# A change to a kernel

A Trainium2 kernel in raw Bass. Each change is traced through the code before it is run; then its result is given, and at the end why.

## The inputs

From the reference program:

~~~python
kernel_name = 'mk_flamingo_gated_d2_seqx_r2_a54e1a'
~~~

The reference program's inputs, by name, type and shape:

~~~text
x: float32 [8, 224, 512]
ctx_1024: float32 [8, 750, 512]
mask_BxSxS2_bf1: bool [8, 224, 750]
g_xattn: float32 [2]
g_ffn: float32 [2]
L0_xattn_Wq: float32 [512, 512]
L0_xattn_Wk: float32 [512, 512]
L0_xattn_Wv: float32 [512, 512]
L0_xattn_Wo: float32 [512, 512]
L0_ffn_w1: float32 [2048, 512]
L0_ffn_conv_w: float32 [2048, 1, 3]
L0_ffn_conv_b: float32 [2048]
L0_ffn_w2: float32 [512, 2048]
L1_xattn_Wq: float32 [512, 512]
L1_xattn_Wkv: float32 [512, 1024]
L1_xattn_Wo: float32 [512, 512]
L1_ffn_w_gate: float32 [1408, 512]
L1_ffn_w_up: float32 [1408, 512]
L1_ffn_w_down: float32 [512, 1408]
~~~

## The kernel

This version passes the check below. Parts that the changes do not touch are left out, as marked.

~~~python
from contextlib import ExitStack
import concourse.bass as bass
from concourse import mybir
F32 = mybir.dt.float32
BF16 = mybir.dt.bfloat16
I32 = mybir.dt.int32
U8 = mybir.dt.uint8
ALU = mybir.AluOpType
ACT = mybir.ActivationFunctionType
AX = mybir.AxisListType
P = 128
B, S, D, M = 8, 224, 512, 750
HALF = S // 2
KC = D // P
# ... lines 15 to 20 left out
class Chain:
    def __init__(self, eng, sem):
        self.eng, self.sem, self.base, self.k = eng, sem, 0, 0
    def link(self, ins):
        ins.then_inc(self.sem, 1)
        self.k += 1
        self.eng.wait_ge(self.sem, self.base + self.k)
    def enter_loop(self, i, per_turn):
        self.before = self.base + self.k
        self.per_turn = per_turn
        self.base, self.k = i * per_turn + self.before, 0
    def leave_loop(self, turns):
        assert self.k == self.per_turn, ("links in a turn", self.k)
        self.base, self.k = self.before + turns * self.per_turn, 0
def inverse_root(link, v, y, t):
# ... lines 36 to 39 left out
    for _ in range(3):
# ... lines 41 to 48 left out
class Item:
    def __init__(self, index, parity, last=None):
        self.index, self.parity, self.number = index, parity, last
    def __add__(self, n):
        if self.number is not None:
            return Item(self.index + n, (self.parity + n) % 2, self.number + n)
        return Item(self.index + n, (self.parity + n) % 2)
    def __eq__(self, other):
        return self.number is not None and self.number == other.number
    def exists(self):
        return self.number is None or 0 <= self.number < B
def cross_attention(nc, tag, x_in, x_out, ctx_t, weights, gate, masks, H):
    DK = D // H
    HC = H // KC
    G = HC // 2
    GROUPS = H // G
    VW = 2 * DK + 1
    scale = float(DK) ** -0.5
    stacked = DK == 32
    H2 = H // 2
    def quarter_units(q, b):
        kq = b + 1 if q < 3 else b + 2
        cc = (q + 1) % KC
        units = []
        if q == 3 and (b + 2).exists():
            units += [("X", 0, b + 2), ("X", 1, b + 2)]
        maxima = []
        if q == 2 and (b + 1).exists():
            maxima = [("M", 0, b + 1)]
        if q == 0 and b.exists() and b.number != 0 and stacked:
            maxima = [("M", 1, b)]
        chunk = [("K", (cc, 0), kq), ("K", (cc, 1), kq), ("Q", cc, kq)] if kq.exists() else []
        if q == 1 and (b + -1).exists():
            units += [("OT", 0, b + -1), ("OT", 1, b + -1)] + chunk + [("OP", 0, b + -1), ("OP", 1, b + -1)]
        else:
            units += chunk[:1] + maxima + chunk[1:] if stacked else maxima + chunk
        if (b + 1).exists():
            turn = ((0, 1, 2), (3,), (4, 5), ()) if stacked else ((0, 1), (2,), (3, 4, 5), ())
            units += [("V", j, b + 1) for j in turn[q]]
        return units
    def last_unit(q, b):
        return [("M", 1, b + 1)] if q == 3 and (b + 1).exists() and not stacked else []
    def slots_of(q, b):
        units = quarter_units(q, b)
        use = (2, 0) if len(units) <= 2 * HC else (2, 0, 1, 3)
        open_slots = sorted(4 * j + k for j in range(HC) for k in use)
        slots = [[] for _ in range(4 * HC)]
        at = [open_slots[i * len(open_slots) // len(units)] for i in range(len(units))]
        if q == 0 and not stacked and units and units[-1][0] == "V":
            at = [0, 1, 3, 6, 7][5 - len(units):]
        if units and units[0][0] == "OT" and not stacked:
            at[:2] = [0, 1]
        for slot, u in zip(at, units):
            slots[slot].append(u)
        return slots
    def prologue_steps(b):
        steps = [("X", 0, b), ("X", 1, b)]
        for cc in range(KC):
            steps += [("K", (cc, 0), b), ("K", (cc, 1), b), ("Q", cc, b)]
        for h in range(H):
            steps += [("heads", h, b)]
            steps += [("V", j, b) for j in range(NJ) if j * H // NJ == h]
            if h in (H2, H2 + 1):
                steps += [("X", h - H2, b + 1)]
            if h == H2 + 1:
                steps += [("M", 0, b)]
        return steps + [("M", 1, b), ("K", (0, 0), b + 1), ("K", (0, 1), b + 1), ("Q", 0, b + 1)]
    with ExitStack() as ctx:
        def sb(name, shape, dt):
# ... lines 118 to 125 stand in the diff
        k_tmp = sb("k_tmp", [P, 2, 2, M], BF16)
        q_tmp = sb("q_tmp", [P, 2, 2, S], BF16)
        k_st = sb("k_st", [P, 2, 16 * M], BF16)
        q_st = sb("q_st", [P, 2, 16 * S], BF16)
        v_st = sb("v_st", [P, 2, NJ, H, VW], BF16)
        p32 = sb("p32", [P, 2, NJ * S], F32)
# ... lines 132 to 134 left out
        xnT = sb("xnT", [P, 2, KC, S], BF16)
# ... lines 136 to 139 left out
        nm = sb("nm", [HALF, 2, H], F32)
        m_parts = sb("m_parts", [H2, 2, 3, S], BF16)
        o32 = sb("o32", [P, 2 if stacked else 1, 2, D], F32)
        o_lo = sb("o_lo", [P, 2, G, DK], F32)
        o_rec = sb("o_rec", [P, 2, G], F32)
        oT = sb("oT", [P, 2, KC, S], BF16)
# ... lines 146 to 149 left out
        if masks:
            ident_b = sb("ident_b", [P, P], BF16)
            carrier = sb("carrier", [P, 2], F32)
            mask8 = sb("mask8", [HALF, 2, M], U8)
            maskT8 = sb("maskT8", [MC, NJ, S], U8)
            mask_b = sb("mask_b", [HALF, 2, 2, M], BF16)
# ... lines 156 to 162 left out
        def fresh_queries(bank, k):
            t = bank.rearrange("p (c s) -> p c s", c=KC)
            return t[:, :, 0 if k == 0 else 2 * P - S:P]
        def maxima_banks(b, h, s):
            return (sm, psum[:, 0:2, :], psum[:, 2:4, :])[(2 * h + s) % 3] if b.number == 0 else sm
        w_in = [sem(f"w_in{n}") for n in range(4)]
        g_in, ctx_in, x_in_s, xres_in = sem("g_in"), sem("ctx_in"), sem("x_in"), sem("xres_in")
# ... lines 170 to 175 stand in the diff
        ctx_hi, ctx_split = sem("ctx_hi"), sem("ctx_split")
        xn_ready = sem("xn_ready")
        unit_mm, unit_hi, unit_done = sem("unit_mm"), sem("unit_hi"), sem("unit_done")
        st_ready, exp_done, phi_done, plo_done, pv_done = (
            sem("st_ready"), sem("exp_done"), sem("phi_done"), sem("plo_done"), sem("pv_done"))
        moments, roots = sem("moments"), sem("roots")
        sm_ready, sm_done, o_done = sem("sm_ready"), sem("sm_done"), sem("o_done")
# ... lines 183 to 189 stand in the diff
        class Units:
            def __init__(self, per_row=UBODY):
                self.base, self.k, self.per_row, self.start = 0, 0, per_row, 0
            def next(self):
                self.k += 1
                return self.base + self.k
            def bank(self):
                return banks[:, (self.start + self.k) % 2, :]
            def enter_loop(self, i):
                self.before = self.base + self.k
                self.base, self.k, self.start = self.before + i * (2 * self.per_row), 0, self.before
            def leave_loop(self):
                assert self.k == 2 * self.per_row, (self.k, self.per_row)
                self.base, self.k = self.before + PAIRS * 2 * self.per_row, 0
# ... lines 204 to 223 left out
        def k_stack(par, h, rows):
            return k_st[0:rows, par, h * M:(h + 1) * M]
        def q_stack(par, h, rows):
            return q_st[0:rows, par, h * S:(h + 1) * S]
# ... lines 228 to 233 left out
        block = ctx.enter_context(nc.Block())
        @block.sync
        def _(sp):
            def load_weights():
                for n in range(4):
                    stage = k_st[:, n // 2, :].bitcast(F32)[:, (n % 2) * KC * D:(n % 2 + 1) * KC * D]
                    sp.dma_start(stage.rearrange("p (c n) -> p c n", c=KC),
                                 weights[n].rearrange("(c p) n -> p c n", p=P)).then_inc(w_in[n], 16)
            sp.dma_start(g_sb[:, :], gate.partition_broadcast(P)).then_inc(g_in, 16)
            units = Units()
            def value(v):
                return v if isinstance(v, int) else sp.snap(v)
            def settle():
                sp.sem_inc(sp_steps, 1)
            def load_ctx(b, kh):
                at = 0 if b.number == 0 else value(b.index)
                if not (b.number == 0 and kh == 0):
                    sp.wait_ge(ctx_split, value(b.index * 2 + kh))
                    settle()
                sp.dma_start(c32[:, :, :], ctx_t[bass.ds(at, 1), :, :, kh * MK:(kh + 1) * MK].rearrange(
                    "o p c m -> p (o c) m")).then_inc(ctx_in, 16)
            def load_x(b):
                if b.number == 0:
                    at = 0
                else:
                    at = value(b.index)
                    sp.wait_ge(xn_ready, at)
                    settle()
                sp.dma_start(xin[:, :, :], x_in[bass.ds(at, 1), :, :, :].rearrange(
                    "o s p d -> p (o s) d")).then_inc(x_in_s, 16)
            def load_masks(b):
                if not masks:
                    return
                if b.number == 0:
                    at = 0
                else:
                    at, turned = value(b.index), value(b.index * 2)
# ... lines 271 to 276 left out
            def load_residual(b):
                at, sent = value(b.index), value(b.index * 32 + 1)
                sp.wait_ge(out_sent, sent)
                settle()
                sp.dma_start(xo[:, :, :], x_in[bass.ds(at, 1), :, :, :].rearrange(
                    "o s p d -> p (o s) d")).then_inc(xres_in, 16)
            def store(b, s, n_done):
                at, n_done = value(b.index), value(n_done)
                sp.wait_ge(unit_done, n_done)
# ... lines 286 to 302 stand in the diff
                    c0 = (0 if stacked else 8) + g * H2
                    dst = q_st[m_row + part:m_row + part + 1, b.parity, c0 * S:(c0 + H2) * S]
                    sp.dma_start(dst.rearrange("o (h s) -> o h s", h=H2),
                                 m_parts[:, g, part, :]).then_inc(m_in[g], 16)
            def after_unit(unit):
# ... lines 308 to 316 stand in the diff
                    store(b, k, n)
            def prologue(b):
                load_x(b + 1)
                load_ctx(b + 1, 0)
                for step in prologue_steps(b):
                    if step[0] == "heads":
                        if step[1] == 0:
                            load_masks(b + 1)
                        continue
                    if step == ("M", 1, b):
                        load_ctx(b + 1, 1)
                    after_unit(step)
            def quarter(q, b):
                if q == 2 and (b + 2).exists():
# ... lines 331 to 343 stand in the diff
            load_ctx(row, 0)
            load_weights()
            load_ctx(row, 1)
            load_masks(row)
            sp.wait_ge(w_hi, 4)
            sp.wait_ge(w_lo, 4)
            def enter(i):
                units.enter_loop(i)
            def leave():
                units.leave_loop()
# ... lines 354 to 356 left out
        def _(pool):
            chain = Chain(pool, pool_own)
            chain.link(nc.gpsimd.memset(ident[:, :], 0.0))
            nc.gpsimd.affine_select(out=ident[:, :], in_=ident[:, :], compare_op=ALU.not_equal, fill=1.0, base=0,
# ... lines 361 to 364 left out
            nc.gpsimd.memset(v_st[:, :, :, :, DK:DK + 1], 1.0).then_inc(preset, 1)
            def row_roots(b):
                v, y, t, half_v, eps, minus_half, three_halves = (root[:, k, :] for k in range(7))
                pool.wait_ge(moments, b.index + 1)
                if b.number != 0:
# ... lines 370 to 385 left out
            ones = k_st[m_row:m_row + 3, :, 0:16 * M] if stacked else k_st[m_row:m_row + 3, :, 8 * M:16 * M]
# ... lines 387 to 393 left out
            def quarter(q, b):
                if b.exists():
                    for h in range(q * HC, (q + 1) * HC):
                        if h == 2 * HC + HC // 2 and (b + 2).exists():
                            row_roots(b + 2)
                        hd = b.index * H + h
                        pool.wait_ge(phi_done, hd + 1)
                        if not (b.number == 0 and h < 2):
# ... lines 402 to 406 left out
        def _(act):
            units = Units()
            act.wait_ge(g_in, 16)
            nc.scalar.activation(tg[:, :], g_sb[:, :], ACT.Tanh).then_inc(gate_ready, 1)
            def split_weights():
                for n in range(4):
                    act.wait_ge(w_in[n], 16)
                    stage = k_st[:, n // 2, :].bitcast(F32)[:, (n % 2) * KC * D:(n % 2 + 1) * KC * D]
                    nc.scalar.activation(w_sb[:, n, 0, :, :].rearrange("p c n -> p (c n)"), stage,
                                         ACT.Copy).then_inc(w_hi, 1)
            def split_ctx(b, kh, after):
                if after is not None:
                    act.wait_ge(unit_mm, after)
                act.wait_ge(ctx_in, (b.index * 2 + kh + 1) * 16)
                nc.scalar.activation(chl[:, 0, :, kh * MK:(kh + 1) * MK], c32[:, :, :], ACT.Copy).then_inc(ctx_hi, 1)
            def mask_bias(b):
                if masks:
                    act.wait_ge(mask_in, (b.index + 1) * 16)
                    if b.number is None or b.number >= 2:
                        act.wait_ge(sm_done, (b.index - 1) * (2 * H))
                    nc.scalar.activation(mask_b[:, b.parity, :, :], mask8[:, :, :], ACT.Copy, scale=MASKED,
                                         bias=-MASKED).then_inc(mask_ready, 1)
            def mask_bias_t(b):
                if masks:
                    act.wait_ge(maskT_in, (b.index + 1) * 16)
                    if b.number is None or b.number >= 2:
                        act.wait_ge(st_ready, b.index * H)
                    nc.scalar.activation(maskT_b[:, b.parity, :, :], maskT8[:, :, :], ACT.Copy, scale=MASKED,
# ... lines 435 to 441 stand in the diff
                if kind == "OP":
                    return
                act.wait_ge(unit_mm, n)
                if kind == "K":
                    cc, kh = k
                    if b.number is None or b.number > 0 or cc >= 2:
                        moved = b.index + 1 if cc >= 2 else b.index
                        act.wait_ge(st_in[(cc - 2) % KC], moved * (N_ST_DMA * 16))
                    ins = nc.scalar.activation(k_tmp[:, cc % 2, 0, kh * MK:(kh + 1) * MK], bank[:, 0:MK], ACT.Copy)
                elif kind == "Q":
                    ins = nc.scalar.activation(q_tmp[:, k % 2, 0, :], bank[:, 0:S], ACT.Copy)
                elif kind == "V":
                    if k == 0 and (b.number is None or b.number >= 2):
                        act.wait_ge(pv_done, (b.index - 1) * H)
                    ins = nc.scalar.activation(v_st[0:MC, b.parity, k, :, 0:DK],
                                               bank[0:MC, :].rearrange("p (h d) -> p h d", h=H), ACT.Copy)
                elif kind == "X":
                    ins = nc.scalar.activation(xnT[:, 0, :, k * HALF:(k + 1) * HALF],
                                               bank[:, 0:KC * HALF].rearrange("p (c s) -> p c s", c=KC), ACT.Copy)
                elif kind == "M":
                    if b.number is None or b.number > 0:
                        act.wait_ge(m_in[k], b.index * 48)
                    ins = nc.scalar.activation(m_parts[:, k, 0, :], bank[0:H2, 0:S], ACT.Copy)
                else:
                    ins = nc.scalar.activation(oT[:, 0, :, k * P:min(S, (k + 1) * P)], fresh_queries(bank, k), ACT.Copy)
                ins.then_inc(unit_hi, 1)
            def exponentials(b, h):
                hd = b.index * H + h
                par = h % 2
                act.wait_ge(st_ready, H + hd + 1)
                early = b.number == 0 and h < 2
# ... lines 473 to 476 left out
            def exponentials_hi(b, h):
                hd = b.index * H + h
                par = h % 2
                act.wait_ge(exp_done, hd + 1)
                if not (b.number == 0 and h < 2):
                    act.wait_ge(pv_done, hd - 1)
                nc.scalar.activation(p_hl[0:MC, par, 0, :], p32[0:MC, par, :], ACT.Copy).then_inc(phi_done, 1)
            def prologue(b):
                split_ctx(b, 0, None)
                split_weights()
                split_ctx(b, 1, None)
                for step in prologue_steps(b):
# ... lines 489 to 491 left out
                            mask_bias_t(b)
                        continue
                    if step == ("M", 1, b):
                        split_ctx(b + 1, 0, units.k)
                    unit_hi_part(step)
# ... lines 497 to 518 stand in the diff
                    unit_hi_part(unit)
            walk(act.Fori, quarter, prologue, units.enter_loop, units.leave_loop)
        @block.vector
        def _(dve):
            own = Chain(dve, dve_own)
            link = Linker(nc, own)
            units = Units()
            his = Units(UBODY - 2)
            def split_weights():
                for n in range(4):
                    dve.wait_ge(w_hi, n + 1)
                    stage = k_st[:, n // 2, :].bitcast(F32)[:, (n % 2) * KC * D:(n % 2 + 1) * KC * D]
# ... lines 531 to 543 left out
                                                  ALU.subtract, ALU.mult)
                ins.then_inc(xn_ready, 1)
            def split_ctx(b, kh):
                cols = slice(kh * MK, (kh + 1) * MK)
                dve.wait_ge(ctx_hi, b.index * 2 + kh + 1)
                nc.vector.tensor_tensor(chl[:, 1, :, cols], c32[:, :, :], chl[:, 0, :, cols],
# ... lines 550 to 556 stand in the diff
                if kind == "OP":
                    dve.wait_ge(unit_mm, n)
                    dve.wait_ge(xres_in, (b.index + 1) * 16)
                    nc.vector.scalar_tensor_tensor(xo[:, k, :], bank[0:HALF, :], tg[0:HALF, 0:1], xo[:, k, :],
                                                   ALU.mult, ALU.add).then_inc(unit_done, 1)
                    return
                dve.wait_ge(unit_hi, his.next())
                if kind == "K":
                    cc, kh = k
                    cols = slice(kh * MK, (kh + 1) * MK)
                    ins = nc.vector.tensor_tensor(k_tmp[:, cc % 2, 1, cols], bank[:, 0:MK],
                                                  k_tmp[:, cc % 2, 0, cols], ALU.subtract)
                elif kind == "Q":
                    ins = nc.vector.tensor_tensor(q_tmp[:, k % 2, 1, :], bank[:, 0:S], q_tmp[:, k % 2, 0, :],
                                                  ALU.subtract)
                elif kind == "V":
                    ins = nc.vector.tensor_tensor(v_st[0:MC, b.parity, k, :, DK + 1:VW],
                                                  bank[0:MC, :].rearrange("p (h d) -> p h d", h=H),
                                                  v_st[0:MC, b.parity, k, :, 0:DK], ALU.subtract)
                elif kind == "X":
                    cols = slice(k * HALF, (k + 1) * HALF)
                    ins = nc.vector.tensor_tensor(xnT[:, 1, :, cols],
                                                  bank[:, 0:KC * HALF].rearrange("p (c s) -> p c s", c=KC),
                                                  xnT[:, 0, :, cols], ALU.subtract)
                elif kind == "OT":
                    cols = slice(k * P, min(S, (k + 1) * P))
                    ins = nc.vector.tensor_tensor(oT[:, 1, :, cols], fresh_queries(bank, k), oT[:, 0, :, cols],
                                                  ALU.subtract)
                elif kind == "M":
                    rest = bank[0:H2, 0:S]
                    link(nc.vector.tensor_tensor(rest, rest, m_parts[:, k, 0, :], ALU.subtract))
                    link(nc.vector.tensor_copy(m_parts[:, k, 1, :], rest))
                    ins = nc.vector.tensor_tensor(m_parts[:, k, 2, :], rest, m_parts[:, k, 1, :], ALU.subtract)
                ins.then_inc(unit_done, 1)
            def maximum(b, h, s):
                dve.wait_ge(sm_ready, (b.index * H + h) * 2 + s + 1)
                out = nm[:, s, h:h + 1]
                sm_ = maxima_banks(b, h, s)
                if masks:
                    if h == 0 and s == 0:
                        dve.wait_ge(mask_ready, b.index * 2 + 1)
                    if b.number is None:
                        nc.vector.memset(carrier[:, s:s + 1], 0.0)
                    ins = nc.vector.tensor_tensor_reduce(
                        out=sm_[0:HALF, 0:2, 0:MK], in0=sm_[0:HALF, 0:2, 0:MK],
                        in1=mask_b[:, b.parity, s, :].rearrange("p (k m) -> p k m", k=2), scale=-1.0,
# ... lines 603 to 606 left out
            def outputs(b, g):
                dve.wait_ge(pv_done, b.index * H + (g + 1) * G)
                acc = ob[:, 0:2 * G * VW].rearrange("p (s g v) -> p s g v", s=2, g=G)
                link(nc.vector.tensor_copy(o_lo[:, :, :, :], acc[:, :, :, DK + 1:VW]))
                link(nc.vector.reciprocal(o_rec[:, :, :], acc[:, :, :, DK]))
                link(nc.vector.tensor_tensor(acc[:, :, :, 0:DK], acc[:, :, :, 0:DK], o_lo[:, :, :, :], ALU.add))
                dst = o32[:, b.parity if stacked else 0, :, g * G * DK:(g + 1) * G * DK].rearrange("p s (g d) -> p s g d", g=G)
                nc.vector.tensor_tensor(dst, acc[:, :, :, 0:DK], o_rec[:, :, :].unsqueeze(3).broadcast_to(
                    [P, 2, G, DK]), ALU.mult).then_inc(o_done, 1)
            def prologue(b):
                row_moments(b)
                normalise(b)
                split_ctx(b, 0)
                split_weights()
                split_ctx(b, 1)
                dve.wait_ge(gate_ready, 1)
                for step in prologue_steps(b):
                    if step == ("K", (0, 0), b):
                        row_moments(b + 1)
                        normalise(b + 1)
                    if step[0] == "heads":
                        for s in range(2):
                            maximum(b, step[1], s)
                        continue
                    if step == ("M", 1, b):
# ... lines 632 to 645 stand in the diff
                    if (b + 1).exists():
                        maximum(b + 1, h, 0)
                    if (h - 1) % G == 0:
                        row, done = (b, h - 2) if h >= 2 else (b + -1, H - 2 + h)
                        if row.exists():
                            outputs(row, done // G)
# ... lines 652 to 662 stand in the diff
                own.enter_loop(i, 2 * LINKS)
                units.enter_loop(i)
                his.enter_loop(i)
            def leave():
                own.leave_loop(PAIRS)
                units.leave_loop()
# ... lines 669 to 672 left out
        def _(pe):
            units = Units()
            pe.sem_inc(st_ready, H)
            pe.wait_ge(preset, 2)
            pe.wait_ge(w_lo, 4)
            def project(out, w_n, w_cols, moving, m_cols, moving_is_w=False):
                for c in range(KC):
                    for n, (a, t) in enumerate(SPLIT_TERMS):
# ... lines 681 to 684 left out
                        ins = nc.tensor.matmul(out, lhs, rhs, start=(c == 0 and n == 0),
                                               stop=(c == KC - 1 and n == 2))
                return ins
            def unit_products(unit):
                kind, k, b = unit
                n = units.next()
                bank = units.bank()
                if kind in ("K", "V"):
                    kh = k[1] if kind == "K" else k * 2 // NJ
                    pe.wait_ge(ctx_split, b.index * 2 + kh + 1)
                if kind == "X" and k == 0:
                    pe.wait_ge(xn_ready, b.index + 1)
                if kind == "OT" and k == 0:
                    pe.wait_ge(o_done, (b.index + 1) * GROUPS)
                if kind == "M":
                    pe.wait_ge(sm_done, (b.index * H + (k + 1) * H2) * 2)
                if kind == "OP" and k == 0:
# ... lines 702 to 704 left out
                if kind == "K":
                    cc, kh = k
                    ins = project(bank[:, 0:MK], 1, slice(cc * P, (cc + 1) * P), chl,
                                  slice(kh * MK, (kh + 1) * MK))
                elif kind == "Q":
                    ins = project(bank[:, 0:S], 0, slice(k * P, (k + 1) * P), xnT, slice(0, S))
                elif kind == "V":
                    ins = project(bank[0:MC, :], 2, slice(0, D), chl, slice(k * MC, (k + 1) * MC), True)
                elif kind == "OP":
                    ins = project(bank[0:HALF, :], 3, slice(0, D), oT, slice(k * HALF, (k + 1) * HALF), True)
                elif kind == "M":
# ... lines 716 to 718 left out
                elif kind == "X":
                    for c in range(KC):
                        ins = nc.tensor.transpose(bank[:, c * HALF:(c + 1) * HALF], xn[:, k, c * P:(c + 1) * P],
                                                  ident[0:HALF, 0:HALF])
                else:
                    t = o32[:, b.parity if stacked else 0, :, :]
                    for c in range(KC):
# ... lines 726 to 728 left out
            def scores_t(b, h):
                hd = b.index * H + h
                if h % HC == 0:
                    pe.wait_ge(st_in[h // HC], (b.index + 1) * (N_ST_DMA * 16))
# ... lines 733 to 736 left out
                if not (b.number == 0 and h == 0):
                    pe.wait_ge(exp_done, hd)
                for j in range(NJ):
                    out = st[0:MC, j // 2, (j % 2) * S:(j % 2 + 1) * S]
                    if masks:
                        nc.tensor.matmul(out, ident_b[0:MC, 0:MC], maskT_b[:, b.parity, j, :], start=True,
                                         stop=False)
                    for t, (at, rows, _) in enumerate(terms):
                        ins = nc.tensor.matmul(out, k_stack(b.parity, at(h), rows)[:, j * MC:(j + 1) * MC],
                                               q_stack(b.parity, at(h), rows), start=(t == 0 and not masks),
                                               stop=(t == len(terms) - 1))
                ins.then_inc(st_ready, 1)
            def scores(b, h, s):
                if h % HC == 0 and s == 0:
                    pe.wait_ge(st_in[h // HC], (b.index + 1) * (N_ST_DMA * 16))
                n = (b.index * H + h) * 2 + s
                sm_ = maxima_banks(b, h, s)
                if b.number != 0:
# ... lines 755 to 757 left out
                for t, (at, _, rows) in enumerate(terms):
                    for kh in range(2):
                        ins = nc.tensor.matmul(sm_[0:HALF, kh, 0:MK],
                                               q_stack(b.parity, at(h), rows)[:, s * HALF:(s + 1) * HALF],
                                               k_stack(b.parity, at(h), rows)[:, kh * MK:(kh + 1) * MK],
                                               start=(t == 0), stop=(t == len(terms) - 1))
                ins.then_inc(sm_ready, 1)
            def values(b, h):
                hd = b.index * H + h
                pe.wait_ge(phi_done, hd + 1)
                pe.wait_ge(plo_done, hd + 1)
                if h % G == 0 and not (b.number == 0 and h == 0):
                    pe.wait_ge(o_done, b.index * GROUPS + h // G)
                for s in range(2):
                    c0 = (s * G + h % G) * VW
                    for j in range(NJ):
                        for part, width in ((0, VW), (1, DK + 1)):
                            ins = nc.tensor.matmul(
                                ob[:, c0:c0 + width],
                                p_hl[0:MC, h % 2, part, j * S + Q0[s]:j * S + Q0[s] + P],
                                v_st[0:MC, b.parity, j, h, 0:width], start=(j == 0 and part == 0),
                                stop=(j == NJ - 1 and part == 1))
# ... lines 780 to 788 left out
            def quarter(q, b):
                slots = slots_of(q, b)
                for j in range(HC):
                    h = q * HC + j
                    for unit in slots[4 * j]:
                        unit_products(unit)
                    if b.exists():
                        scores_t(b, h)
                    for unit in slots[4 * j + 1]:
                        unit_products(unit)
                    if (b + 1).exists():
                        scores(b + 1, h, 0)
                    if h < 2 and (b + -1).exists():
                        values(b + -1, H - 2 + h)
                    elif h >= 2 and b.exists():
                        values(b, h - 2)
                    for unit in slots[4 * j + 2]:
                        unit_products(unit)
                    if (b + 1).exists():
                        scores(b + 1, h, 1)
                    for unit in slots[4 * j + 3]:
                        unit_products(unit)
# ... lines 811 to 819 stand in the diff
    NG = FC // GC
    RING = 4
    W = F * D // P
    with ExitStack() as ctx:
        def sb(name, shape, dt):
            return ctx.enter_context(nc.sbuf_tensor(f"{tag}_{name}", shape, dt))
        def pb(name, shape, dt=F32):
            return ctx.enter_context(nc.psum_tensor(f"{tag}_{name}", shape, dt))
        def sem(name):
            return ctx.enter_context(nc.semaphore(f"{tag}_{name}"))
        w32 = sb("w32", [P, 2, W], F32)
        w1q = sb("w1q", [P, KC, F], BF16)
# ... lines 832 to 857 left out
        xqT = sb("xqT", [P, KC, S], BF16)
# ... lines 859 to 876 left out
        w_in = [[sem(f"w_in{n}_{q}") for q in range(4)] for n in range(2)]
        small_in, x_in_s, xres_in, out_sent = sem("small_in"), sem("x_in"), sem("xres_in"), sem("out_sent")
# ... lines 879 to 890 left out
        QH = FC // 2
# ... lines 892 to 910 left out
        block = ctx.enter_context(nc.Block())
        @block.sync
        def _(sp):
            sp.dma_start(xin[:, :, :], x_in[0:1, :, :, :].rearrange("o s p d -> p (o s) d")).then_inc(x_in_s, 16)
            sp.dma_start(cw[:, :, :], conv_w).then_inc(small_in, 16)
            sp.dma_start(cb[:, :], conv_b).then_inc(small_in, 16)
            sp.dma_start(g_sb[:, :], gate.partition_broadcast(P)).then_inc(small_in, 16)
            for n, w, c in ((0, w1T, KC), (1, w2T, FC)):
# ... lines 919 to 924 left out
            def turn(b, par):
                if in_range(b + 1):
                    sp.wait_ge(xn_ready, b + 1)
                    sp.sem_inc(sp_steps, 1)
                    sp.dma_start(xin[:, :, :], x_in[bass.ds(b + 1, 1), :, :, :].rearrange(
# ... lines 930 to 934 left out
                sp.dma_start(xres[:, :, :], x_in[bass.ds(b - 1, 1), :, :, :].rearrange(
                    "o s p d -> p (o s) d")).then_inc(xres_in, 16)
                for s in range(2):
                    sp.wait_ge(y_ready, (b - 1) * 2 + s + 2)
                    sp.sem_inc(sp_steps, 1)
                    sp.dma_start(x_out[bass.ds(b - 1, 1), s:s + 1, :, :].rearrange("o s p d -> p (o s d)"),
                                 xo[:, s, :]).then_inc(out_sent, 16)
            turns(sp.Fori, turn)
# ... lines 943 to 948 stand in the diff
            pool.wait_ge(preset, 2)
            nc.gpsimd.affine_select(out=ident[:, :], in_=ident[:, :], compare_op=ALU.not_equal, fill=1.0, base=0,
                                    pattern=[[-1, P]], channel_multiplier=1).then_inc(preset, 1)
            pool.wait_ge(preset, 3)
            nc.gpsimd.tensor_copy(ident_b[:, :], ident[:, :]).then_inc(preset, 1)
# ... lines 954 to 959 left out
            def turn(b, par):
                if in_range(b - 1):
                    pool.wait_ge(sB_ready, b)
                    for q in range(2):
                        part = h[:, 1 - par, q * QH:(q + 1) * QH, :]
                        nc.gpsimd.tensor_tensor(part, part, sB[:, :].unsqueeze(1).broadcast_to([P, QH, S]),
# ... lines 966 to 968 left out
        def _(act):
# ... lines 970 to 978 left out
            def prepare(b):
                act.wait_ge(xT_ready, b + 1)
                for s in range(2):
                    nc.scalar.activation(xqT[:, :, s * HALF:(s + 1) * HALF],
                                         xT_ps[:, s * 512:s * 512 + KC * HALF].rearrange("p (c s) -> p c s", c=KC),
# ... lines 984 to 1011 left out
        def _(dve):
# ... lines 1013 to 1098 left out
            def round_hidden(b, par, q):
                dve.wait_ge(h_scaled, b * 2 + q + 1)
                part = slice(q * QH, (q + 1) * QH)
# ... lines 1102 to 1143 left out
        def _(pe):
# ... lines 1145 to 1239 left out
def fp4_ffn(nc, tag, x_in, x_out, w_gate, w_up, w_down, gate):
# ... lines 1241 to 1243 left out
    GROUPS = [(0, 512), (512, 512), (1024, F - 1024)]
    TR = [(0, 4), (4, 4), (8, 3)]
    NG = len(GROUPS)
    x_in = x_in.rearrange("b s p d -> (b s p) d").rearrange("(t p) d -> t p d", p=P)
    x_out = x_out.rearrange("b s p d -> (b s p) d").rearrange("(t p) d -> t p d", p=P)
    with ExitStack() as ctx:
        def sb(name, shape, dt):
            return ctx.enter_context(nc.sbuf_tensor(f"{tag}_{name}", shape, dt))
        def pb(name, shape, dt=F32):
            return ctx.enter_context(nc.psum_tensor(f"{tag}_{name}", shape, dt))
        def sem(name):
            return ctx.enter_context(nc.semaphore(f"{tag}_{name}"))
# ... lines 1256 to 1291 left out
        g_in, x_in_s, xres_in, out_sent = sem("g_in"), sem("x_in"), sem("xres_in"), sem("out_sent")
# ... lines 1293 to 1309 left out
        def weight_blocks(n):
            c, cols = piece(n)[1]
            view = staged(n, w32).rearrange("p (c n) -> p c n", c=c)
            f0, m = TR[n % NG]
            if n < 2 * NG:
                return [([view[:, f, k * P:(k + 1) * P] for f in range(m)],
                         lambda part, k=k: gu[:, n // NG, part, k, f0 * P:(f0 + m) * P]) for k in range(KC)]
            return [([view[:, k, f * P:(f + 1) * P] for k in range(KC)],
                     lambda part, f=f: wd[:, part, f0 + f, :]) for f in range(m)]
# ... lines 1319 to 1342 left out
        def _(sp):
            for n in range(NP):
# ... lines 1345 to 1348 left out
                if n == 0:
                    sp.dma_start(g_sb[:, :], gate.partition_broadcast(P)).then_inc(g_in, 16)
                    sp.dma_start(xin[:, :], x_in[0, :, :]).then_inc(x_in_s, 16)
            for t in (1, 2):
                sp.wait_ge(xn_ready, t)
                sp.dma_start(xin[:, :], x_in[t, :, :]).then_inc(x_in_s, 16)
# ... lines 1355 to 1373 left out
        def _(pool):
# ... lines 1375 to 1410 left out
        def _(act):
# ... lines 1412 to 1429 left out
            def h_hi(t, g):
                act.wait_ge(tb_mm, h_use(t + 1, g))
                f0, m = TR[g]
# ... lines 1433 to 1448 left out
        def _(dve):
# ... lines 1450 to 1489 left out
            def make_h(t, par, g):
                c0, w = GROUPS[g]
# ... lines 1492 to 1503 left out
            def h_lo(t, g):
                f0, m = TR[g]
# ... lines 1506 to 1550 left out
        def _(pe):
            pe.wait_ge(preset, 2)
            k = 0
            for n in range(NP):
                pe.wait_ge(w_quant, n + 1)
                for src, _ in weight_blocks(n):
# ... lines 1557 to 1563 left out
            def x_transpose(t):
# ... lines 1565 to 1567 left out
                for c in range(KC):
                    ins = nc.tensor.transpose(tb[:, c * P:(c + 1) * P], xq[:, c * P:(c + 1) * P], ident[:, :])
                ins.then_inc(tb_mm, 1)
            def gate_up(t, g):
# ... lines 1572 to 1575 left out
                c0, w = GROUPS[g]
                for n, bank in enumerate((gp, up)):
                    for k in range(KC):
                        for j, (a, b) in enumerate(SPLIT_TERMS):
                            ins = nc.tensor.matmul(bank[:, g, 0:w], xqT[:, a, k, :], gu[:, n, b, k, c0:c0 + w],
                                                   start=(k == 0 and j == 0), stop=(k == KC - 1 and j == 2))
                ins.then_inc(gu_ready, 1)
            def h_transpose(t, par, g):
# ... lines 1584 to 1586 left out
                f0, m = TR[g]
                for c in range(m):
                    ins = nc.tensor.transpose(tb[:, c * P:(c + 1) * P], hq[:, par, (f0 + c) * P:(f0 + c + 1) * P],
# ... lines 1590 to 1608 left out
            for g in range(NG):
                gate_up(0, g)
            x_transpose(1)
            turns(pe.Fori, turn)
FFN1_LINKS = 27
# ... lines 1614 to 1621 stand in the diff
def kernel(x, ctx_1024, mask_BxSxS2_bf1, g_xattn, g_ffn, L0_xattn_Wq, L0_xattn_Wk, L0_xattn_Wv, L0_xattn_Wo,
           L0_ffn_w1, L0_ffn_conv_w, L0_ffn_conv_b, L0_ffn_w2, L1_xattn_Wq, L1_xattn_Wkv, L1_xattn_Wo,
           L1_ffn_w_gate, L1_ffn_w_up, L1_ffn_w_down):
    import numpy as np
    import concourse.bacc as bacc
    from concourse.bass_utils import run_bass_kernel_spmd
    lay = np.ascontiguousarray
    mask = np.asarray(mask_BxSxS2_bf1).view(np.uint8)
    arrays = {
        "x": lay(np.asarray(x).reshape(B, 2, HALF, D)),
        "ctx_t": lay(np.asarray(ctx_1024).reshape(B, M, KC, P).transpose(0, 3, 2, 1)),
        "mask": lay(mask),
        "mask_t": lay(mask.transpose(0, 2, 1)),
        "g_xattn": lay(g_xattn),
        "g_ffn": lay(g_ffn),
        "Wq0T": lay(np.asarray(L0_xattn_Wq).T),
        "Wk0T": lay(np.asarray(L0_xattn_Wk).T),
        "Wv0T": lay(np.asarray(L0_xattn_Wv).T),
        "Wo0T": lay(np.asarray(L0_xattn_Wo).T),
        "w1T": lay(np.asarray(L0_ffn_w1).T),
        "conv_w": lay(np.asarray(L0_ffn_conv_w).reshape(-1, P, 3).transpose(1, 0, 2)),
        "conv_b": lay(np.asarray(L0_ffn_conv_b).reshape(-1, P).T),
        "w2T": lay(np.asarray(L0_ffn_w2).T),
# ... lines 1645 to 1652 left out
    args = [nc.dram_tensor(f"in_{k}", a.shape, mybir.dt.from_np(a.dtype), kind="ExternalInput").ap()
            for k, a in arrays.items()]
    out = nc.dram_tensor("out", (B, 2, HALF, D), F32, kind="ExternalOutput").ap()
# ... lines 1656 to 1658 left out
~~~

## The check

Each version is built for the chip and then run in the instruction-level simulator with its race detector on. The run must end, and the outputs must be finite and agree with the reference within bounds. A version can fail by a data race, a semaphore race, a deadlock, NaN or inf, wrong values, a read of memory that it has not written, or a refusal by the build. The simulator fills memory that was never written with NaN and refuses most reads of bytes that still belong to an earlier tile. The race detector takes semaphore waits and drains, with what follows from them, as order. Queue order serves between TensorE's matmuls and transposes, except in the row-tile case below; on another engine it does not order a compute instruction's write after an earlier compute instruction's read, whatever the distance. It also counts as data races, when nothing orders them, two engines on one PSUM bank and 32-partition quadrant, reads included; two matmuls from different row tiles of one tiling mode into one bank and quadrant; and two Pool instructions in which different Q7 cores both read or both write the same 16 partitions, the cores being counted from each operand's start partition. A wait on an engine's compute instruction covers its earlier compute instructions. Most reads of SBUF or PSUM bytes last written under another tensor's name are refused, padding included.

## Change 1, to the kernel above

~~~diff
--- before.py
+++ after.py
@@ -118,8 +118,12 @@
             return ctx.enter_context(nc.sbuf_tensor(f"{tag}_{name}", shape, dt))
         def pb(name, shape):
             return ctx.enter_context(nc.psum_tensor(f"{tag}_{name}", shape, F32))
+        sems = []
         def sem(name):
-            return ctx.enter_context(nc.semaphore(f"{tag}_{name}"))
+            sems.append(nc.alloc_semaphore(f"{tag}_{name}"))
+            return sems[-1]
+        q_dram = nc.dram_tensor(f"{tag}_q", (KC, 2, P, S), BF16, kind="Internal").ap()
+        k_dram = nc.dram_tensor(f"{tag}_k", (KC, 2, P, M), BF16, kind="Internal").ap()
         w_sb = sb("w", [P, 4, 2, KC, D], BF16)
         c32 = sb("c32", [P, KC, MK], F32)
         chl = sb("chl", [P, 2, KC, M], BF16)
@@ -170,6 +174,7 @@
         st_in = [sem(f"st_in{c}") for c in range(KC)]
         m_in = [sem(f"m_in{g}") for g in range(2)]
         out_sent = sem("out_sent")
+        k_sent, q_sent = sem("k_sent"), sem("q_sent")
         sp_steps = sem("sp_steps")
         preset = sem("preset")
         w_hi, w_lo, gate_ready = sem("w_hi"), sem("w_lo"), sem("gate_ready")
@@ -183,7 +188,7 @@
         dve_own, pool_own = sem("dve_own"), sem("pool_own")
         if masks:
             mask_in, maskT_in, mask_ready = sem("mask_in"), sem("maskT_in"), sem("mask_ready")
-        N_ST_DMA = 6 * HC
+        N_ST_DMA = 6
         mid = Item(3, 1)
         UBODY = sum(len(quarter_units(q, b) + last_unit(q, b)) for q, b in ((2, mid), (3, mid), (0, mid + 1), (1, mid + 1)))
         PAIRS = (B - 2) // 2
@@ -286,17 +291,20 @@
                 settle()
                 sp.dma_start(x_out[bass.ds(at, 1), s:s + 1, :, :].rearrange(
                     "o s p d -> p (o s d)"), xo[:, s, :]).then_inc(out_sent, 16)
-            def regroup(b, cc, n_done, stack, tmp, width, parts):
+            def regroup(b, cc, n_done, sent, tmp, dram, stack, width, parts):
                 sp.wait_ge(unit_done, n_done)
+                sp.dma_start(dram[cc].rearrange("a p n -> p a n"), tmp[:, cc % 2, :, :]).then_inc(sent, 16)
+                n_used = value((b.index - 1) * H + (cc + 1) * HC)
+                n_sent = value((b.index * KC + cc + 1) * 16)
                 if b.number is None or b.number >= 2:
-                    n_used = value((b.index - 1) * H + (cc + 1) * HC)
                     settle()
                     sp.wait_ge(st_ready, n_used)
+                sp.wait_ge(sent, n_sent)
                 for (row, col), part in zip(((0, 0), (32, 0), (64, 0)) if stacked else ((0, 0), (64, 0), (0, 8)), parts):
-                    for h in range(HC):
-                        c0 = col + cc * HC + h
-                        sp.dma_start(stack[row:row + DK, b.parity, c0 * width:(c0 + 1) * width],
-                                     tmp[h * DK:(h + 1) * DK, cc % 2, part, :]).then_inc(st_in[cc], 16)
+                    c0 = col + cc * HC
+                    sp.dma_start(stack[row:row + DK, b.parity, c0 * width:(c0 + HC) * width].rearrange(
+                        "p (h n) -> p h n", h=HC), dram[cc, part].rearrange(
+                        "(h p) n -> p h n", h=HC)).then_inc(st_in[cc], 16)
             def move_maxima(b, g, n_done):
                 sp.wait_ge(unit_done, n_done)
                 for part in range(3):
@@ -308,9 +316,9 @@
                 kind, k, b = unit
                 n = units.next()
                 if kind == "K" and k[1] == 1:
-                    regroup(b, k[0], value(n), k_st, k_tmp, M, (0, 1, 0))
+                    regroup(b, k[0], value(n), k_sent, k_tmp, k_dram, k_st, M, (0, 1, 0))
                 elif kind == "Q":
-                    regroup(b, k, value(n), q_st, q_tmp, S, (0, 0, 1))
+                    regroup(b, k, value(n), q_sent, q_tmp, q_dram, q_st, S, (0, 0, 1))
                 elif kind == "M":
                     move_maxima(b, k, n)
                 elif kind == "OP":
@@ -331,13 +339,12 @@
                     load_x(b + 2)
                     load_ctx(b + 2, 0)
                     load_masks(b + 2)
-                if q == 3:
-                    if (b + 2).exists():
-                        load_ctx(b + 2, 1)
                 if q == 0 and (b + -1).exists():
                     load_residual(b + -1)
                 for unit in quarter_units(q, b) + last_unit(q, b):
                     after_unit(unit)
+                    if unit[:2] == ("Q", KC - 1) and (b + 2).exists():
+                        load_ctx(b + 2, 1)
             sp.sem_inc(out_sent, 1)
             row = Item(0, 0, 0)
             load_x(row)
@@ -435,7 +442,7 @@
                                          bias=-MASKED).then_inc(mask_ready, 1)
             def unit_hi_part(unit):
                 kind, k, b = unit
-                if unit[:2] == ("K", (0, 0)) and b.number != 0:
+                if unit[:2] == ("K", (0, 0)) and b.number == 1:
                     split_ctx(b, 1, None)
                 n = units.next()
                 bank = units.bank()
@@ -497,22 +504,26 @@
                 mask_bias(b + 1)
             def quarter(q, b):
                 if q == 3 and (b + 2).exists():
-                    split_ctx(b + 2, 0, units.base + units.k)
+                    split_ctx(b + 2, 1, units.base + units.k)
                 if q == 1 and (b + 1).exists():
                     mask_bias_t(b + 1)
                 slots = slots_of(q, b)
+                def unit_step(unit):
+                    unit_hi_part(unit)
+                    if unit[:2] == ("K", (KC - 1, 1)) and (b + 2).exists():
+                        split_ctx(b + 2, 0, None)
                 for j in range(HC):
                     for unit in slots[4 * j]:
-                        unit_hi_part(unit)
+                        unit_step(unit)
                     if b.exists():
                         exponentials(b, q * HC + j)
                     for unit in slots[4 * j + 1]:
-                        unit_hi_part(unit)
+                        unit_step(unit)
                     if b.exists():
                         exponentials_hi(b, q * HC + j)
                     for k in (2, 3):
                         for unit in slots[4 * j + k]:
-                            unit_hi_part(unit)
+                            unit_step(unit)
                 if q == 3 and (b + 2).exists():
                     mask_bias(b + 2)
                 for unit in last_unit(q, b):
@@ -550,7 +561,7 @@
                                         ALU.subtract).then_inc(ctx_split, 1)
             def unit_lo_part(unit):
                 kind, k, b = unit
-                if unit[:2] == ("K", (0, 0)) and b.number != 0:
+                if unit[:2] == ("K", (0, 0)) and b.number == 1:
                     split_ctx(b, 1)
                 n = units.next()
                 bank = units.bank()
@@ -632,14 +643,18 @@
                         split_ctx(b + 1, 0)
                     unit_lo_part(step)
             def quarter(q, b):
-                if q == 3 and (b + 2).exists():
-                    split_ctx(b + 2, 0)
                 slots = slots_of(q, b)
+                def unit_step(unit):
+                    unit_lo_part(unit)
+                    if unit[:2] == ("K", (KC - 1, 1)) and (b + 2).exists():
+                        split_ctx(b + 2, 0)
                 for j in range(HC):
                     h = q * HC + j
+                    if q == 3 and j == 1 and (b + 2).exists():
+                        split_ctx(b + 2, 1)
                     for k in (0, 1):
                         for unit in slots[4 * j + k]:
-                            unit_lo_part(unit)
+                            unit_step(unit)
                     preparing = q == 2 and (b + 2).exists()
                     if preparing and j == HC - 1:
                         normalise(b + 2)
@@ -652,11 +667,11 @@
                     if preparing and j == (HC - 2) // 2:
                         row_moments(b + 2)
                     for unit in slots[4 * j + 2]:
-                        unit_lo_part(unit)
+                        unit_step(unit)
                     if (b + 1).exists():
                         maximum(b + 1, h, 1)
                     for unit in slots[4 * j + 3]:
-                        unit_lo_part(unit)
+                        unit_step(unit)
                 for unit in last_unit(q, b):
                     unit_lo_part(unit)
             def enter(i):
@@ -811,9 +826,10 @@
                 for unit in last_unit(q, b):
                     unit_products(unit)
             walk(pe.Fori, quarter, prologue, units.enter_loop, units.leave_loop)
+    return sems
 LINKS_PER_ROW = 44 - 14
 ROUND = 1.5 * 2.0 ** 23
-def bit_ffn(nc, tag, x_in, x_out, w1T, conv_w, conv_b, w2T, gate):
+def bit_ffn(nc, tag, x_in, x_out, w1T, conv_w, conv_b, w2T, gate, old_sems):
     F = w1T.shape[1]
     FC = F // P
     GC = 2
@@ -943,6 +959,7 @@
             sp.wait_ge(out_sent, B * 2 * 16 + 1)
         @block.gpsimd
         def _(pool):
+            nc.clear_and_free_semaphores(old_sems)
             nc.gpsimd.memset(ones[:, :], 1.0).then_inc(preset, 1)
             pool.wait_ge(preset, 1)
             nc.gpsimd.memset(ident[:, :], 0.0).then_inc(preset, 1)
@@ -1614,8 +1631,8 @@
 def program(nc, x, ctx_t, mask, mask_t, g_xattn, g_ffn, Wq0T, Wk0T, Wv0T, Wo0T, w1T, conv_w, conv_b, w2T,
             Wq1, Wkv1, Wo1, w_gate, w_up, w_down, out):
     x1, x2, x3 = (nc.dram_tensor(f"x{n}", (B, 2, HALF, D), F32, kind="Internal").ap() for n in (1, 2, 3))
-    cross_attention(nc, "a0", x, x1, ctx_t, (Wq0T, Wk0T, Wv0T, Wo0T), g_xattn[0:1], None, 16)
-    bit_ffn(nc, "f0", x1, x2, w1T, conv_w, conv_b, w2T, g_ffn[0:1])
+    a0_sems = cross_attention(nc, "a0", x, x1, ctx_t, (Wq0T, Wk0T, Wv0T, Wo0T), g_xattn[0:1], None, 16)
+    bit_ffn(nc, "f0", x1, x2, w1T, conv_w, conv_b, w2T, g_ffn[0:1], a0_sems)
     cross_attention(nc, "a1", x2, x3, ctx_t, (Wq1, Wkv1[:, 0:D], Wkv1[:, D:2 * D], Wo1), g_xattn[1:2],
                     (mask, mask_t), 8)
     fp4_ffn(nc, "f1", x3, out, w_gate, w_up, w_down, g_ffn[1:2])
~~~

### Trace

1. Hunks in order:
 - Semaphores come from `nc.alloc_semaphore` and are collected in `sems`. New DRAM buffers `q_dram` and `k_dram` are (KC, 2, P, width) BF16, named by tag.
 - New semaphores `k_sent`, `q_sent`.
 - `N_ST_DMA` goes from `6*HC` to 6.
 - `regroup` sends tmp to DRAM, waits, then issues one DMA per part into the stack.
 - `after_unit` passes the new arguments.
 - SP's `load_ctx(b+2,1)` moves from the start of q 3 to after unit Q 3 (in q 2).
 - ACT and DVE: the kh=1 split at K(0,0) remains only for row 1. Otherwise kh=0 is split after K(3,1), and kh=1 in q 3 (ACT at its start, DVE at j==1).
 - `cross_attention` returns `sems`, and the Pool clears a0's set at the start of `bit_ffn`.

2. Shapes. `dram[cc]` as "a p n -> p a n" is [P,2,n], as is `tmp[:, cc%2, :, :]`, both BF16. The second DMA reads `dram[cc, part]` [P,n] as "(h p) n -> p h n". With H=16, HC=4 and p=32=DK. With H=8, HC=2 and p=64=DK. The destination has DK partitions and HC*width columns from `(col+cc*HC)*width`, the same bytes as the old per-head copies. Partitions are stepped only by dim 0 on the SBUF side. Descriptor counts are at most a few hundred.

3. Counts. Each (row, cc) gives 3 K DMAs and 3 Q DMAs on `st_in[cc]`: 6, or 96 per row. All waits use `N_ST_DMA*16` = 96. `n_sent` = (b*4+cc+1)*16. The order on SP is row 0 cc 0..3, then row 1 cc 0 (prologue), cc 1,2,3 in q 0,1,2, then row 2 cc 0 in q 3. That gives 16,32,48,64,80 and on, reaching 512 at row 7 cc 3. Each send is waited for before the next on the same semaphore, so no two in-flight DMAs fill one count.

4. Can the send of row b overwrite `k_dram[cc]` while row b-1's stack DMAs still read it? SP waits `unit_done` for K(cc,1) of row b. That follows DVE, then `unit_hi`, then ACT. ACT's K(cc) waits `st_in[(cc-2) % KC]`. For cc=0, `st_in[0]` of row b-1 was waited for at K2 of row b-1 (`moved = b.index + 1`), for cc=1 at K3. For cc=2 it is K0 of row b with moved=b, for cc=3 K1 of row b. The full 96 per row includes the Q DMAs, so `q_dram` is covered as well. First trip: row 1, cc 0 was covered by K2 of row 0. The DRAM write-after-read is ordered.

5. Is tmp overwritten early? `st_in` used to count reads of tmp itself. Now the stack DMAs are issued only after `sp.wait_ge(sent, n_sent)`, so 96 on `st_in[cc]` implies that the tmp reads ended. Read-after-write on DRAM uses the same wait, as the Trainium skill's page on DMA demands: the full completion count, since a queue gives no order. The stack's own overwrite still follows `wait_ge(st_ready, n_used)` before any stack DMA.

6. `n_used` is now computed for rows 0 and 1 too. Where `b.number` is 0 or 1 it is a plain integer and is never waited on. The two successive SP waits only add conditions.

7. Does the early split of kh=0 overwrite `chl` that PE still needs? The users of row b+1's half 0 are K(cc,0) and V 0..2 (`k*2//NJ`, NJ=6 as MC*6=750). V 2 is at latest in q 1. K(3,0) precedes K(3,1). ACT's `unit_hi_part` for K(3,1) waited `unit_mm` n, then splits. MK is 375 columns and V 0..2 ends at 375. V 3..5 read the other half. DVE's low half follows `ctx_hi`, hence the same wait. Clean.

8. kh=1: ACT waits `units.base + units.k` at the start of q 3, after all q 2 units with V 5 and K(3,1). DVE follows `ctx_hi`. Sound.

9. `c32` and `ctx_in`. `load_ctx(b+2,0)` waits `ctx_split` ≥ (b+2)*2. For b=0 that is 4, met by the prologue: kh 0 and 1 of row 0, kh 0 at M1, kh 1 at K(0,0) of row 1 (`b.number == 1`). `load_ctx(2,1)` waits 5, given by DVE after K(3,1). For b=1 the next wait is 6, given by DVE at q 3 j==1 of b=0. The last trip is b=5, loading row 7. At b=6 `(b+2).exists()` is false on all engines.

10. Deadlock: is K(0,1) of row b+2 placed before DVE's split at j==1? Stacked q 3: X0,X1,K00,K01,Q0, five units, open slots 0,2,..,14, positions 0,1,3,4,6, giving slots 0,2,6,8,12. K01 is in j=2. Unstacked: five units exceed 2*HC=4, all eight slots are open, `at` = 0,1,3,4,6. K01 is at slot 4, the first slot of j=1, and DVE's split stands before it. K00 at slot 3 needs only kh=0, split in q 2. PE blocked at slot 4 is freed by DVE, whose j=0 work needs nothing after slot 4.

11. ACT at the start of q 3 waits `ctx_in` for kh=1. SP issues it after Q3's regroup, needing `unit_done` of Q3 (q 2), `st_ready` ≥ b*H+H (with PE's initial H, row b-1's heads, long done) and `ctx_split` from DVE's K(3,1) step. ACT has done `split_ctx(b+2,0)` directly after K(3,1). That one needs `load_ctx(b+2,0)`, issued at the start of SP's q 2 before any q 2 unit. No arrow points to ACT's q 3, so there is no cycle.

12. Placement in q 2: stacked units K30,M0,K31,Q3,V4,V5 fall at slots 0,2,4,8,10,12. Unstacked M0,K30,K31,Q3,V3,V4,V5 fall at 0..6. ACT and DVE call `unit_step` in the same unit order. The unit totals behind `UBODY` do not change, and the printed part of DVE's `split_ctx` makes no chain link.

13. Semaphores. a0's set is cleared by the Pool inside f0's Block, after a0's Block has ended. The new `k_sent` and `q_sent` increments are all waited for by SP. f0's semaphores are allocated before the free, so they do not share numbers with a0's. a1 can reuse the freed ones, in a later Block. Could a helper in f0 allocate a freed number after the Pool was traced? The printed lines show no such allocation, and the loop helper's source is not printed. a1's set is never freed and f1 allocates beside it. The printed lists hold some tens each, under the 256 on the core, of which some are reserved.

14. `q_dram` and `k_dram` are wholly written for a cc before the read of that cc, and the tag makes the names distinct for a0 and a1.

15. Weighing: no fault was found. The riskiest new access is the reuse of `k_dram[cc]` row by row, closed by `act.wait_ge(st_in[(cc - 2) % KC], moved * (N_ST_DMA * 16))` in front of the units SP waits for. Next comes the slot-4 K(0,1), closed by DVE's split at `j == 1` ahead of its slots. What doubt remains lies in the clearing of a0's semaphores. The forecast is a pass.

Verdict before the run: it passes the check (chance of passing: 80 in 100).

### Result

The version passed the check. It also gave the right result on a Trainium2 chip.

## Why change 1 passed

A near version failed with a semaphore race:

~~~text
SemaphoreRace: SP (I-7520) increments semaphore 109:f0_x_in from 0 to 16 but is not ordered after Pool (I-7516), which cleared it: on hardware the increment may land before that and be discarded.
~~~

From that version to this one:

~~~diff
--- before.py
+++ after.py
@@ -827,8 +827,8 @@
                     unit_products(unit)
             walk(pe.Fori, quarter, prologue, units.enter_loop, units.leave_loop)
-    nc.clear_and_free_semaphores(sems)
+    return sems
 LINKS_PER_ROW = 44 - 14
 ROUND = 1.5 * 2.0 ** 23
-def bit_ffn(nc, tag, x_in, x_out, w1T, conv_w, conv_b, w2T, gate):
+def bit_ffn(nc, tag, x_in, x_out, w1T, conv_w, conv_b, w2T, gate, old_sems):
     F = w1T.shape[1]
     FC = F // P
@@ -960,4 +960,5 @@
         @block.gpsimd
         def _(pool):
+            nc.clear_and_free_semaphores(old_sems)
             nc.gpsimd.memset(ones[:, :], 1.0).then_inc(preset, 1)
             pool.wait_ge(preset, 1)
@@ -1631,6 +1632,6 @@
             Wq1, Wkv1, Wo1, w_gate, w_up, w_down, out):
     x1, x2, x3 = (nc.dram_tensor(f"x{n}", (B, 2, HALF, D), F32, kind="Internal").ap() for n in (1, 2, 3))
-    cross_attention(nc, "a0", x, x1, ctx_t, (Wq0T, Wk0T, Wv0T, Wo0T), g_xattn[0:1], None, 16)
-    bit_ffn(nc, "f0", x1, x2, w1T, conv_w, conv_b, w2T, g_ffn[0:1])
+    a0_sems = cross_attention(nc, "a0", x, x1, ctx_t, (Wq0T, Wk0T, Wv0T, Wo0T), g_xattn[0:1], None, 16)
+    bit_ffn(nc, "f0", x1, x2, w1T, conv_w, conv_b, w2T, g_ffn[0:1], a0_sems)
     cross_attention(nc, "a1", x2, x3, ctx_t, (Wq1, Wkv1[:, 0:D], Wkv1[:, D:2 * D], Wo1), g_xattn[1:2],
                     (mask, mask_t), 8)
~~~

The easiest place to break is the clearing of a0's semaphores. In the near version `nc.clear_and_free_semaphores(sems)` stood at the end of `cross_attention`. `bit_ffn` then allocated its own set, and the message shows that `f0_x_in` got number 109, which the Pool had cleared. SP's first instruction, the `xin` load with `.then_inc(x_in_s, 16)`, needs no wait, and nothing ordered it after the Pool's clear. The message names this pair: SP increments `109:f0_x_in`, the Pool cleared it, and the increment may be discarded.

Here `bit_ffn` allocates `x_in_s` and the rest of its printed semaphores before its Block. `nc.clear_and_free_semaphores(old_sems)` runs only inside the Pool's part of that Block. The old numbers are still taken when f0's are drawn, so the clear touches none that f0 uses. The next user, a1, comes after f0's Block. The rule that an increment must be ordered after a clear comes from the message. That the end of a Block orders the engines is inferred from the pass.

The DRAM detour also holds. `sp.wait_ge(sent, n_sent)` puts each read after the full landing of its write, which the Trainium skill's page on DMA requires. ACT's waits on `st_in[(cc - 2) % KC]`, at 96 per row, keep a later row from overwriting `k_dram[cc]` or `q_dram[cc]` early.

The trace in hindsight. The forecast was right. Step 13 decided it: f0's numbers are drawn before a0's are freed, which is exactly what the near version lacked. The recounts agree: 6 DMAs and 96 per row on `st_in[cc]`, sends reaching 512, `ctx_split` waits of 4, 5 and 6, and K(0,1) of the unstacked layer at slot 4 behind the split at `j == 1`. Step 13 rested on the loop helper's unprinted source and on the order given by a Block's end; the pass settles for this build that neither brings a race. The chip run gave the right result.

To carry over. When a change clears and frees semaphores between phases of a raw kernel, check whether the next phase can draw the freed numbers and increment one on another engine with nothing ordering that after the clear.
